# A change to a kernel

A Trainium2 kernel in raw Bass. Each change is traced through the code before it is run; then its result is given, and at the end why.

## The inputs

The reference program's inputs, by name, type and shape:

~~~text
x: float32 [16, 64, 256]
ctx_2048: float32 [16, 64, 256]
L0_xattn_w_in: float32 [192, 64]
L0_xattn_b_in: float32 [192]
L0_xattn_w_out: float32 [64, 64]
L0_xattn_b_out: float32 [64]
L0_xattn_w_ct: float32 [64, 64]
L0_xattn_b_ct: float32 [64]
L0_ffn_gate_w: float32 [8, 256]
L0_ffn_w1: float32 [8, 128, 256]
L0_ffn_w2: float32 [8, 256, 128]
L0_ffn_w3: float32 [8, 128, 256]
L0_ffn_ws1: float32 [128, 256]
L0_ffn_ws2: float32 [256, 128]
L0_ffn_ws3: float32 [128, 256]
~~~

## The kernel

This version passes the check below. Parts that the changes do not touch are left out, as marked.

~~~python
from contextlib import ExitStack
import concourse.bass as bass
from concourse import mybir
F32 = mybir.dt.float32
BF16 = mybir.dt.bfloat16
U32 = mybir.dt.uint32
ALU = mybir.AluOpType
ACT = mybir.ActivationFunctionType
P = 128
B, C, T = 16, 64, 256
PAIRS = B * C // P
HALVES = 4 * PAIRS
H, D = 8, 8
HG = 4
BAND = 64
W = P + BAND
NE, INTER = 8, 128
PARTS = 3
# ... lines 19 to 21 left out
NEG = -3.0e38
SLOTS = 5
LOADS = 3
TURNS = 2 * PARTS - 1
# ... lines 26 to 35 left out
    def wait(self, n=None, wait_ge=None):
        (wait_ge or type(self.eng).wait_ge)(self.eng, self.sem, self.base + (n or self.n))
# ... lines 38 to 45 left out
def build(nc, x, ctx_in, w_qkT, b_qk, w_vT, b_v, w_oT, b_o, w_ct, b_ct, gate_wT, w1T, w3T, w2T, ws1T, ws3T, ws2T, out):
    with ExitStack() as st:
# ... lines 48 to 54 left out
        st_ps = ps("st_ps", [P, 2, 512])
        h_ps = ps("h_ps", [P, 512])
        y_ps = ps("y_ps", [P, 512])
        pv_ps = ps("pv_ps", [P, 512])
        m_ps = ps("m_ps", [P, 512])
        q_dram = nc.dram_tensor("q_parts", (2, PARTS, D * H, T), BF16, kind="Internal").ap()
        k_dram = nc.dram_tensor("k_parts", (2, TURNS, D * H, T), BF16, kind="Internal").ap()
        wqk = sb("wqk", [P, 2, P])
        bqk = sb("bqk", [P, 2])
        wv = sb("wv", [P, P])
        bv = sb("bv", [P, 2, P])
        wo = sb("wo", [P, 2, C])
        wct = sb("wct", [P, P])
        bct = sb("bct", [P, 1])
        gw = sb("gw", [P, 2, NE])
# ... lines 70 to 72 left out
        ident = sb("ident", [P, P])
        identb = sb("identb", [P, P], BF16)
        band = sb("band", [P, 2, W])
        iota8 = sb("iota8", [P, NE])
        mhalf = sb("mhalf", [P, 1])
        zrows = sb("zrows", [PARTS, HG * T], BF16)
        xin = sb("xin", [P, T])
        xn = sb("xn", [P, T])
        stat1, mv1, ve1, nm1, rs1 = sb("stat1", [P, 6]), sb("mv1", [P, 2]), sb("ve1", [P, 1]), sb("nm1", [P, 1]), sb("rs1", [P, 1])
        parts = sb("parts", [P, 2, TURNS, T], BF16)
        rest = sb("rest", [P, 2, T])
        qs = sb("qs", [P, 4, HG, T], BF16)
# ... lines 85 to 87 left out
        mparts = sb("mparts", [P, 2, PARTS, 2 * HG], BF16)
        mrest = sb("mrest", [P, 2 * HG])
        mt = sb("mt", [PARTS * 2 * HG, 2, P], BF16)
        pt = sb("pt", [P, 2, 2, HG, W])
        v = sb("v", [P, 2, 2, H, 32])
        vnext = sb("vnext", [P, 2, P])
        o1 = sb("o1", [P, 16, 32])
        rden = sb("rden", [P, 16])
        o2 = sb("o2", [P, 16, 32])
        oT = sb("oT", [P, 2, 2 * T])
        ctx = sb("ctx", [P, T])
        xres = sb("xres", [P, T])
        y = sb("y", [P, T])
        x2 = sb("x2", [P, T])
        x2k = sb("x2k", [P, T])
        stat2, mv2, ve2, nm2, rs2 = sb("stat2", [P, 6]), sb("mv2", [P, 2]), sb("ve2", [P, 1]), sb("nm2", [P, 1]), sb("rs2", [P, 1])
        xn2 = sb("xn2", [P, T])
        xn2T = sb("xn2T", [P, 2, P])
        gT = sb("gT", [NE, P])
        gtop, gdif, gexp, gsum, grec = (sb("gtop", [P, 8]), sb("gdif", [P, NE]), sb("gexp", [P, NE]),
                                        sb("gsum", [P, 1]), sb("grec", [P, 1]))
        prob, ptop, pidx, pidf = sb("prob", [P, NE]), sb("ptop", [P, 8]), sb("pidx", [P, 8], U32), sb("pidf", [P, 2])
        pick, comb, combT, crow, cb = (sb("pick", [P, 2, NE]), sb("comb", [P, NE]), sb("combT", [NE, P]),
                                       sb("crow", [1, NE * P]), sb("cb", [P, NE * P]))
        th, u, g = sb("th", [P, 2 * P]), sb("u", [P, 2 * P]), sb("g", [P, 2, 2 * P])
        gwt = sb("gwt", [P, 2, 2, P])
        res = sb("res", [P, T])
# ... lines 115 to 121 left out
        S = {n: sem(n) for n in NAMES}
        loaded = [sem(f"loaded{j}") for j in range(4)]
        def hold(eng, sem, value):
            eng.wait_ge(sem, value).then_inc(S["held_" + HELD[eng.engine]], 1)
        def wait(eng, s, r, value, alone=False):
            i, low = r
            if value(low) > 0:
                (hold if alone or eng.engine == mybir.EngineType.SP else type(eng).wait_ge)(eng, S[s] if isinstance(s, str) else s, value(i))
        def run(eng, body, link=None, per=0):
# ... lines 131 to 140 left out
        def has_half(k):
            return 0 <= k < HALVES
        def has_pair(p):
            return 0 <= p < PAIRS
        block = st.enter_context(nc.Block())
        @block.sync
        def _(sp):
# ... lines 148 to 159 left out
            def stacks(i, low, off):
                slot = off % 4
                b, hh = slot // 2, slot % 2
# ... lines 163 to 212 left out
        def _(act):
# ... lines 214 to 225 left out
            act.dma_start(w2[:, 0:NE, :], w2T).then_inc(S["w_ffn_in"], 16)
            act.dma_start(w2[:, NE, :], ws2T).then_inc(S["w_ffn_in"], 16)
            def exp(r, j, n):
                i, low = r
                kt, g0 = n // 2, 2 * (n % 2)
                wait(act, "st_done", r, lambda i: 4 * (4 * i + j) + n + 1)
                if n == 0:
                    wait(act, "pv_done", r, lambda i: 4 * i + j - 1)
                act.activation(pt[:, j % 2, kt, g0:g0 + 2, :], st_ps[:, n % 2, 0:2 * W].rearrange("p (h w) -> p h w", h=2),
                               ACT.Exp, scale=float(D) ** -0.5).then_inc(S["exp_done"], 1)
# ... lines 236 to 244 stand in the diff
                wait(act, "hidden_ready", r, lambda i: SLOTS * (i + o) + s)
# ... lines 246 to 266 stand in the diff
                        act.copy(v[:, :, :, :, 0:D].rearrange("p a b h d -> p (a b h) d"),
                                 vnext[:, :, :].rearrange("p a (h d) -> p (a h) d", d=D)).then_inc(S["v_ready"], 1)
                    if j == 0 and tail:
                        tanh(r, -2, 3)
                    if j == 1 and tail:
                        tanh(r, -2, 4)
                    if j == 2 and mid:
# ... lines 274 to 279 stand in the diff
                    if j == 3 and mid:
# ... lines 281 to 296 stand in the diff
                    if j == 2 and mid:
                        wait(act, "x2_ready", r, lambda i: i)
                        wait(act, "res_ready", r, lambda i: i - 1)
                        act.copy(x2k[:, :], x2[:, :]).then_inc(S["x2k_ready"], 1)
            run(act, body)
        @block.gpsimd
        def _(pool):
# ... lines 304 to 323 left out
            def normalize(r, p, n, src, ve, nm, rs, dst, used):
# ... lines 325 to 328 left out
                pool.tensor_scalar(dst[:, :], src[:, :], nm[:, 0:1], rs[:, 0:1], ALU.add,
                                   ALU.mult).then_inc(S["xn_ready" if n == 1 else "xn2_ready"], 1)
            def band_cut(r, j, kt):
                wait(pool, "exp_done", r, lambda i: 4 * (4 * i + j) + 2 * kt + 2, alone=True)
                edge = BAND * (1 + kt)
                low_side = pt[:, j % 2, kt, :, 0:edge]
                high_side = pt[:, j % 2, kt, :, edge:W]
                pool.affine_select(out=low_side, in_=low_side, compare_op=ALU.is_ge, fill=0.0,
                                   base=BAND - BAND * kt, pattern=[[0, HG], [1, edge]],
                                   channel_multiplier=-1).then_inc(S["band_done"], 1)
# ... lines 339 to 350 stand in the diff
                pool.tensor_tensor(gwt[:, s % 2, :, :].rearrange("p e t -> p (e t)"), g[:, s % 2, :],
                                   cb[:, e0 * P:(e0 + 2) * P], ALU.mult).then_inc(S["gated_ready"], 1)
            def body(r):
                i, low = r
                mid, tail = has_pair(low - 1), has_pair(low - 2)
                for j in range(4):
                    here = has_half(4 * low + j)
# ... lines 358 to 384 stand in the diff
            link = Link(dve, S["dve_link"])
            dve.memset(wqk[:, :, :], 0.0).then_inc(S["zeros_ready"], 1)
            dve.memset(wv[:, :], 0.0).then_inc(S["zeros_ready"], 1)
            dve.memset(wo[:, :, :], 0.0).then_inc(S["zeros_ready"], 1)
            dve.memset(wct[:, :], 0.0).then_inc(S["zeros_ready"], 1)
            dve.memset(zrows[:, :].bitcast(U32), 0).then_inc(S["zeros_ready"], 1)
            def norm_stats(src, stat, mv, ve, nm, ready):
                link(dve.bn_stats(stat[:, :], src[:, :]))
                link.wait(wait_ge=hold)
                link(dve.bn_aggr(mv[:, :], stat[:, :]))
                link.wait()
                dve.tensor_scalar(nm[:, :], mv[:, 0:1], -1.0, None, ALU.mult)
                dve.tensor_scalar(ve[:, :], mv[:, 1:2], EPS, None, ALU.add).then_inc(S[ready], 1)
            def row_max(r, j, n):
                qt = n // 2
                wait(dve, "s_done", r, lambda i: 4 * (4 * i + j + 2) + n + 1, alone=True)
                for hd in range(2):
                    col = 2 * (2 * (n % 2) + hd) + qt
                    ins = dve.tensor_tensor_reduce(masked[:, 2 * n + hd, :], s_ps[:, n % 2, W * hd:W * hd + W], band[:, qt, :], 1.0, NEG,
                                                   ALU.add, ALU.max, mx[:, j % 2, col:col + 1])
                ins.then_inc(S["max_done"], 1)
            def max_head(r, j):
                wait(dve, "mt_done", r, lambda i: 4 * i + j + 1)
# ... lines 408 to 423 stand in the diff
                dve.transpose(o1[:, :, :].rearrange("p a b -> p (a b)"), pv_ps[:, :]).then_inc(S["pv_read"], 1)
            def divide_recip(r, b, p):
                wait(dve, "pv_read", r, lambda i: 2 * (i + p) + b + 1)
                link(dve.reciprocal(rden[:, :], o1[:, :, D]))
            def divide_back(r, b, p):
                link(dve.tensor_tensor(o2[:, :, 0:D], o1[:, :, 0:D], rden[:, :].unsqueeze(2).to_broadcast([P, 16, D]), ALU.mult))
                link.wait()
                wait(dve, "o_done", r, lambda i: i + p)
                dve.transpose(oT[:, b, :], o2[:, :, :].rearrange("p a b -> p (a b)")).then_inc(S["oT_ready"], 1)
            def hidden(r, o, s):
                n = len(experts_of(s)) * P
                wait(dve, "tanh_done", r, lambda i: SLOTS * (i + o) + s + 1)
                link(dve.scalar_tensor_tensor(out=u[:, 0:n], in0=th[:, 0:n], scalar=1.0, in1=h_ps[:, 0:n],
                                              op0=ALU.add, op1=ALU.mult))
                link.wait()
                if s == 0:
                    wait(dve, "down_done", r, lambda i: SLOTS * (i + o))
                    dst = gwt[:, 0, 0, :]
                else:
                    wait(dve, "gated_ready", r, lambda i: 4 * (i + o) + max(s - 2, 0))
# ... lines 444 to 569 stand in the diff
            def scores(r, j, n):
                slot, qt, g0 = (j + 2) % 4, n // 2, 2 * (n % 2)
                if n == 0:
                    wait(pe, loaded[slot], r, lambda i: 16 * LOADS * (i + (j + 2) // 4 + 1))
                wait(pe, "max_done", r, lambda i: 4 * (4 * i + j + 2) + n - 1)
                for hd in range(2):
                    ins = pe.matmul(s_ps[:, n % 2, W * hd:W * hd + W], qs[:, slot, g0 + hd, P * qt:P * qt + P],
                                    ks[:, slot, g0 + hd, BAND * qt:BAND * qt + W], start=True, stop=True)
                ins.then_inc(S["s_done"], 1)
            def scores_t(r, j, n):
                kt, g0 = n // 2, 2 * (n % 2)
# ... lines 581 to 596 stand in the diff
                b, hh = slot // 2, slot % 2
                wait(pe, "band_done", r, lambda i: 4 * (4 * i + j - 1) + 2 * kt + 2)
                if kt == 0:
                    wait(pe, "v_ready", r, lambda i: i + (j + 3) // 4)
                    if hh == 0:
                        wait(pe, "pv_read", r, lambda i: (4 * i + j - 1) // 2 if isinstance(i, int) else 2 * i + (j - 1) // 2)
                for gq in range(HG):
                    ins = pe.matmul(pv_ps[32 * gq:32 * gq + 32, T * hh + BAND * kt:T * hh + BAND * kt + W],
                                    v[:, kt, b, HG * hh + gq, :], pt[:, (j - 1) % 2, kt, gq, :],
                                    start=(kt == 0), stop=(kt == 1), skip_group_check=True)
                if kt == 1:
                    ins.then_inc(S["pv_done"], 1)
            def up(r, o, s):
# ... lines 610 to 615 left out
                for t, w in enumerate((w1, w3)):
                    for n, e in enumerate(es):
                        c0 = (2 * t + n) * P
                        for c in range(2):
                            ins = pe.matmul(h_ps[:, c0:c0 + P], w[:, c, e * INTER:(e + 1) * INTER], xn2T[:, c, :],
                                            start=(c == 0), stop=(c == 1))
                ins.then_inc(S["up_done"], 1)
            def down(r, o, s):
                es = experts_of(s)
                if s == 0:
                    wait(pe, "hidden_ready", r, lambda i: SLOTS * (i + o) + 1)
                    wait(pe, "res_ready", r, lambda i: i + o)
                else:
                    wait(pe, "gated_ready", r, lambda i: 4 * (i + o) + s)
                for n, e in enumerate(es):
# ... lines 631 to 748 stand in the diff
_IN = ["x", "ctx_in", "w_qkT", "b_qk", "w_vT", "b_v", "w_oT", "b_o", "w_ct", "b_ct", "gate_wT", "w1T", "w3T", "w2T",
       "ws1T", "ws3T", "ws2T"]
def kernel(x, ctx_2048, L0_xattn_w_in, L0_xattn_b_in, L0_xattn_w_out, L0_xattn_b_out, L0_xattn_w_ct, L0_xattn_b_ct,
           L0_ffn_gate_w, L0_ffn_w1, L0_ffn_w2, L0_ffn_w3, L0_ffn_ws1, L0_ffn_ws2, L0_ffn_ws3):
    import numpy as np
# ... lines 754 to 759 left out
    ins = {
# ... lines 761 to 781 left out
~~~

## The check

Each version is built for the chip and then run in the instruction-level simulator with its race detector on. The run must end, and the outputs must be finite and agree with the reference within bounds. A version can fail by a data race, a semaphore race, a deadlock, NaN or inf, wrong values, a read of memory that it has not written, or a refusal by the build. The simulator fills memory that was never written with NaN and refuses most reads of bytes that still belong to an earlier tile.

## Change 1, to the kernel above

~~~diff
--- before.py
+++ after.py
@@ -236,9 +236,9 @@
             def max_rows(r, j):
                 wait(act, "mt_done", r, lambda i: 4 * i + j + 2)
                 if has_half(4 * r[1] + j):
-                    wait(act, "st_done", r, lambda i: 4 * (4 * i + j) + 2)
+                    wait(act, "st_done", r, lambda i: 4 * (4 * i + j) + 1)
                 wait(act, "row_in", r, lambda i: 16 * (4 * i + j))
-                act.copy(mt[:, (j + 1) % 2, :], st_ps[0:PARTS * 2 * HG, 1, 2 * W:]).then_inc(S["mt_ready"], 1)
+                act.copy(mt[:, (j + 1) % 2, :], st_ps[0:PARTS * 2 * HG, 0, 2 * W:]).then_inc(S["mt_ready"], 1)
             def tanh(r, o, s):
                 n = len(experts_of(s)) * P
                 wait(act, "up_done", r, lambda i: SLOTS * (i + o) + s + 1)
@@ -246,21 +246,28 @@
                 act.activation(th[:, 0:n], h_ps[:, 0:n], ACT.Tanh, scale=0.5).then_inc(S["tanh_done"], 1)
             def body(r):
                 i, low = r
-                mid, tail = has_pair(low - 1), has_pair(low - 2)
+                mid, tail, new = has_pair(low - 1), has_pair(low - 2), has_pair(low + 1)
                 for j in range(4):
                     here = has_half(4 * low + j)
+                    if has_half(4 * low + j + 1):
+                        max_rows(r, j)
                     if here:
                         exp(r, j, 0)
-                    if j == 0 and has_pair(low + 1):
+                    if j == 3 and mid:
+                        wait(act, "gdif_ready", r, lambda i: i)
+                        act.activation(gexp[:, :], gdif[:, :], ACT.Exp, accum_out=gsum[:, :]).then_inc(S["gexp_ready"], 1)
+                        tanh(r, -1, 1)
+                    if j == 0 and new:
                         wait(act, "qk_done", r, lambda i: i + 2)
                         wait(act, "parts_out", r, lambda i: 16 * 4 * (i + 1))
                         for t in range(2):
                             act.activation(parts[:, t, 0, :], m_ps[:, T * t:T * t + T], ACT.Identity,
                                            bias=bqk[:, t:t + 1]).then_inc(S["part1_ready"], 1)
-                    if has_half(4 * low + j + 1):
-                        max_rows(r, j)
                     if here:
                         exp(r, j, 1)
+                    if j == 0 and new:
+                        wait(act, "rest_ready", r, lambda i: i + 2)
+                        act.copy(parts[:, :, 1, :], rest[:, :, :]).then_inc(S["part2_ready"], 1)
                     if j == 0 and has_pair(low):
                         wait(act, "vnext_ready", r, lambda i: i + 1)
                         wait(act, "pv_done", r, lambda i: 4 * i)
@@ -274,6 +281,9 @@
                         wait(act, "xt_done", r, lambda i: i)
                         wait(act, "up_done", r, lambda i: SLOTS * (i - 1))
                         act.copy(xn2T[:, :, :].rearrange("p c t -> p (c t)"), m_ps[:, 0:2 * P]).then_inc(S["xt_ready"], 1)
+                    if here:
+                        exp(r, j, 2)
+                    if j == 2 and mid:
                         wait(act, "gt_done", r, lambda i: i)
                         act.copy(gT[:, :], m_ps[0:NE, 0:P]).then_inc(S["gt_ready"], 1)
                         tanh(r, -1, 0)
@@ -281,16 +291,6 @@
                         wait(act, "combt_done", r, lambda i: i)
                         wait(act, "crow_in", r, lambda i: 16 * (i - 1))
                         act.copy(combT[:, :], m_ps[0:NE, 0:P]).then_inc(S["combt_ready"], 1)
-                        tanh(r, -1, 1)
-                    if here:
-                        exp(r, j, 2)
-                    if j == 0 and has_pair(low + 1):
-                        wait(act, "rest_ready", r, lambda i: i + 2)
-                        act.copy(parts[:, :, 1, :], rest[:, :, :]).then_inc(S["part2_ready"], 1)
-                    if j == 2 and mid:
-                        wait(act, "gdif_ready", r, lambda i: i)
-                        act.activation(gexp[:, :], gdif[:, :], ACT.Exp, accum_out=gsum[:, :]).then_inc(S["gexp_ready"], 1)
-                    if j == 3 and mid:
                         tanh(r, -1, 2)
                     if here:
                         exp(r, j, 3)
@@ -339,12 +339,13 @@
                 pool.affine_select(out=high_side, in_=high_side, compare_op=ALU.is_ge, fill=0.0,
                                    base=BAND + BAND * kt - edge, pattern=[[0, HG], [-1, W - edge]],
                                    channel_multiplier=1).then_inc(S["band_done"], 1)
+            def spread(r, o):
+                wait(pool, "gated_ready", r, lambda i: 4 * (i + o))
+                wait(pool, "crow_in", r, lambda i: 16 * (i + o + 1), alone=True)
+                pool.partition_broadcast(cb[:, :], crow[:, :], P).then_inc(S["cb_ready"], 1)
             def weigh(r, o, s):
                 e0 = experts_of(s)[0]
                 if s == 1:
-                    wait(pool, "gated_ready", r, lambda i: 4 * (i + o))
-                    wait(pool, "crow_in", r, lambda i: 16 * (i + o + 1), alone=True)
-                    pool.partition_broadcast(cb[:, :], crow[:, :], P).then_inc(S["cb_ready"], 1)
                     wait(pool, "cb_ready", r, lambda i: i + o + 1)
                 wait(pool, "hidden_ready", r, lambda i: SLOTS * (i + o) + s + 1)
                 wait(pool, "down_done", r, lambda i: SLOTS * (i + o) + s - 1)
@@ -358,27 +359,29 @@
                     if j == 0 and low == -1:
                         normalize(r, 1, 1, xin, ve1, nm1, rs1, xn, "v_done")
                         constants()
+                    if j == 0 and tail:
+                        weigh(r, -2, 1)
+                    if j == 1 and tail:
+                        weigh(r, -2, 3)
                     if here:
                         band_cut(r, j, 0)
-                    if j == 1 and tail:
-                        weigh(r, -2, 4)
-                    if here:
-                        band_cut(r, j, 1)
                     if j == 0 and has_pair(low + 1):
                         wait(pool, "parts_out", r, lambda i: 16 * 4 * (i + 1))
                         wait(pool, "part2_ready", r, lambda i: i + 2)
                         pool.tensor_tensor(parts[:, :, 2, :], rest[:, :, :], parts[:, :, 1, :],
                                            ALU.subtract).then_inc(S["parts_ready"], 1)
                     if j == 0 and tail:
-                        weigh(r, -2, 3)
+                        weigh(r, -2, 2)
                     if j == 1 and mid:
                         normalize(r, -1, 2, x2, ve2, nm2, rs2, xn2, "xt_done")
-                    if j == 3 and mid:
-                        weigh(r, -1, 1)
+                    if j == 1 and tail:
+                        weigh(r, -2, 4)
                     if j == 3 and has_pair(low + 2):
                         normalize(r, 2, 1, xin, ve1, nm1, rs1, xn, "v_done")
-                    if j == 3 and mid:
-                        weigh(r, -1, 2)
+                    if here:
+                        band_cut(r, j, 1)
+                    if j == 3 and mid:
+                        spread(r, -1)
             run(pool, body)
         @block.vector
         def _(dve):
@@ -408,16 +411,16 @@
                 wait(dve, "max_done", r, lambda i: 4 * (4 * i + j + 3))
                 dve.tensor_copy(mparts[:, j % 2, 0, :], mx[:, j % 2, :]).then_inc(S["head_ready"], 1)
             def max_part(r, j, step):
-                q = (j + 1) % 2
+                q = j % 2
                 if step == 0:
-                    wait(dve, "mparts_ready", r, lambda i: 4 * i + j + 1)
-                    wait(dve, "head_ready", r, lambda i: 4 * i + j + 2)
+                    wait(dve, "mparts_ready", r, lambda i: 4 * i + j + 2)
+                    wait(dve, "head_ready", r, lambda i: 4 * i + j + 3)
                     dve.tensor_tensor(mrest[:, :], mx[:, q, :], mparts[:, q, 0, :], ALU.subtract).then_inc(S["mrest_ready"], 1)
                 if step == 1:
-                    wait(dve, "mrest_ready", r, lambda i: 4 * i + j + 2)
+                    wait(dve, "mrest_ready", r, lambda i: 4 * i + j + 3)
                     dve.tensor_copy(mparts[:, q, 1, :], mrest[:, :]).then_inc(S["mid_ready"], 1)
                 if step == 2:
-                    wait(dve, "mid_ready", r, lambda i: 4 * i + j + 2)
+                    wait(dve, "mid_ready", r, lambda i: 4 * i + j + 3)
                     dve.tensor_tensor(mparts[:, q, 2, :], mrest[:, :], mparts[:, q, 1, :], ALU.subtract).then_inc(S["mparts_ready"], 1)
             def divide_turn(r, b, p):
                 wait(dve, "pv_done", r, lambda i: 4 * (i + p) + 2 * b + 2)
@@ -444,126 +447,144 @@
                     dst = g[:, s % 2, 0:n]
                 dve.scalar_tensor_tensor(out=dst, in0=u[:, 0:n], scalar=0.5, in1=h_ps[:, 2 * P:2 * P + n],
                                          op0=ALU.mult, op1=ALU.mult).then_inc(S["hidden_ready"], 1)
+            def first_rest(r):
+                wait(dve, "part1_ready", r, lambda i: 2 * (i + 2))
+                wait(dve, "parts_ready", r, lambda i: i + 1)
+                for t in range(2):
+                    ins = dve.scalar_tensor_tensor(out=rest[:, t, :], in0=m_ps[:, T * t:T * t + T],
+                                                   scalar=bqk[:, t:t + 1], in1=parts[:, t, 0, :],
+                                                   op0=ALU.add, op1=ALU.subtract)
+                ins.then_inc(S["rest_ready"], 1)
+            def part_copies(r):
+                wait(dve, "part2_ready", r, lambda i: i + 2)
+                wait(dve, "parts_out", r, lambda i: 16 * 4 * (i + 1))
+                dve.tensor_copy(parts[:, 1, PARTS:TURNS, :], parts[:, 1, 0:TURNS - PARTS, :]).then_inc(S["dup_ready"], 1)
+            def next_v(r):
+                if r[1] == -1:
+                    dve.wait_ge(S["w_v_in"], 16 * 6)
+                wait(dve, "v_done", r, lambda i: i + 2)
+                wait(dve, "v_ready", r, lambda i: i + 1)
+                dve.tensor_tensor(vnext[:, :, :].rearrange("p a d -> p (a d)"), m_ps[:, 0:2 * P],
+                                  bv[:, :, :].rearrange("p a d -> p (a d)"), ALU.add).then_inc(S["vnext_ready"], 1)
+            def gate(r):
+                wait(dve, "ctx_in", r, lambda i: 32 * i)
+                wait(dve, "ct_done", r, lambda i: i - 1)
+                wait(dve, "o_done", r, lambda i: i)
+                dve.scalar_tensor_tensor(out=y[:, :], in0=m_ps[:, 0:T], scalar=0.0, in1=ctx[:, :],
+                                         op0=ALU.max, op1=ALU.mult).then_inc(S["y_ready"], 1)
+            def residual(r):
+                if r[1] == 1:
+                    dve.wait_ge(S["w_ct_in"], 16 * 4)
+                wait(dve, "x2k_ready", r, lambda i: i - 1)
+                wait(dve, "xn2_ready", r, lambda i: i - 1)
+                wait(dve, "ct_done", r, lambda i: i)
+                dve.scalar_tensor_tensor(out=x2[:, :], in0=m_ps[:, 0:T], scalar=bct[:, 0:1], in1=xres[:, :],
+                                         op0=ALU.add, op1=ALU.add).then_inc(S["x2_ready"], 1)
+                wait(dve, "x2_ready", r, lambda i: i)
+                norm_stats(x2, stat2, mv2, ve2, nm2, "ve2_ready")
+            def result(r):
+                wait(dve, "x2k_ready", r, lambda i: i - 1)
+                wait(dve, "out_done", r, lambda i: 16 * (i - 2))
+                wait(dve, "down_done", r, lambda i: SLOTS * (i - 1))
+                dve.tensor_tensor(res[:, :], y_ps[:, 0:T], x2k[:, :], ALU.add).then_inc(S["res_ready"], 1)
             def body(r):
                 i, low = r
-                mid, tail = has_pair(low - 1), has_pair(low - 2)
+                mid, tail, new = has_pair(low - 1), has_pair(low - 2), has_pair(low + 1)
                 for j in range(4):
-                    ahead, rows = has_half(4 * low + j + 2), has_half(4 * low + j + 1)
+                    ahead = has_half(4 * low + j + 2)
                     b, p = {0: (1, -1), 3: (0, 0)}.get(j, (0, -99))
                     ends = has_pair(low + p)
-                    if rows:
-                        max_part(r, j, 0)
                     if ahead:
                         row_max(r, j, 0)
-                    if j == 0:
-                        if low == -1:
-                            dve.wait_ge(S["x_in"], 16)
-                            norm_stats(xin, stat1, mv1, ve1, nm1, "ve1_ready")
-                            dve.memset(qs[:, :, :, :].rearrange("p a b c -> p (a b c)").bitcast(U32), 0).then_inc(S["zeros_ready"], 1)
-                            dve.memset(v[:, :, :, :, :], 1.0).then_inc(S["consts_ready"], 1)
-                            dve.memset(o2[:, :, :], 1.0).then_inc(S["consts_ready"], 1)
-                            for e in range(NE):
-                                dve.memset(iota8[:, e:e + 1], float(e)).then_inc(S["consts_ready"], 1)
-                            dve.wait_ge(S["consts_ready"], 2 + NE)
-                            dve.wait_ge(S["ident_ready"], 2)
-                            dve.wait_ge(S["w_qk_in"], 16 * 8)
-                    if rows:
-                        max_part(r, j, 1)
+                    if j == 0 and low == -1:
+                        dve.wait_ge(S["x_in"], 16)
+                        norm_stats(xin, stat1, mv1, ve1, nm1, "ve1_ready")
+                        dve.memset(qs[:, :, :, :].rearrange("p a b c -> p (a b c)").bitcast(U32), 0).then_inc(S["zeros_ready"], 1)
+                        dve.memset(v[:, :, :, :, :], 1.0).then_inc(S["consts_ready"], 1)
+                        dve.memset(o2[:, :, :], 1.0).then_inc(S["consts_ready"], 1)
+                        for e in range(NE):
+                            dve.memset(iota8[:, e:e + 1], float(e)).then_inc(S["consts_ready"], 1)
+                        dve.wait_ge(S["consts_ready"], 2 + NE)
+                        dve.wait_ge(S["ident_ready"], 2)
+                        dve.wait_ge(S["w_qk_in"], 16 * 8)
+                    if j == 0 and new:
+                        first_rest(r)
+                    if j == 3 and mid:
+                        wait(dve, "gexp_ready", r, lambda i: i)
+                        link(dve.reciprocal(grec[:, :], gsum[:, :]))
                     if ends:
                         divide_turn(r, b, p)
-                    if j == 2 and tail:
-                        wait(dve, "x2k_ready", r, lambda i: i - 1)
-                        wait(dve, "out_done", r, lambda i: 16 * (i - 2))
-                        wait(dve, "down_done", r, lambda i: SLOTS * (i - 1))
-                        dve.tensor_tensor(res[:, :], y_ps[:, 0:T], x2k[:, :], ALU.add).then_inc(S["res_ready"], 1)
-                    if rows:
-                        max_part(r, j, 2)
-                    if j == 0 and has_pair(low + 1):
-                        wait(dve, "part1_ready", r, lambda i: 2 * (i + 2))
-                        wait(dve, "parts_ready", r, lambda i: i + 1)
-                        for t in range(2):
-                            ins = dve.scalar_tensor_tensor(out=rest[:, t, :], in0=m_ps[:, T * t:T * t + T],
-                                                           scalar=bqk[:, t:t + 1], in1=parts[:, t, 0, :],
-                                                           op0=ALU.add, op1=ALU.subtract)
-                        ins.then_inc(S["rest_ready"], 1)
+                    if j == 3 and mid:
+                        link.wait()
+                        link(dve.tensor_scalar(prob[:, :], gexp[:, :], grec[:, 0:1], None, ALU.mult))
+                        prob_at = link.n
+                    if ahead:
+                        row_max(r, j, 1)
+                    if j == 3 and mid:
+                        link.wait(prob_at, wait_ge=hold)
+                        link(dve.max(ptop[:, :], prob[:, :]))
+                        top_at = link.n
                     if ends:
                         divide_recip(r, b, p)
                         turned = link.n
+                    if j == 1 and mid:
+                        gate(r)
+                    if j == 2 and tail:
+                        result(r)
+                    if j == 3 and mid:
+                        link.wait(top_at, wait_ge=hold)
+                        link(dve.max_index(pidx[:, :], ptop[:, :], prob[:, :]))
+                        index_at = link.n
                     if ahead:
-                        row_max(r, j, 1)
-                    if ends:
-                        link.wait(turned)
-                        divide_back(r, b, p)
-                    if j == 0 and tail:
-                        hidden(r, -2, 3)
-                    if j == 1 and mid:
-                        wait(dve, "ctx_in", r, lambda i: 32 * i)
-                        wait(dve, "ct_done", r, lambda i: i - 1)
-                        wait(dve, "o_done", r, lambda i: i)
-                        dve.scalar_tensor_tensor(out=y[:, :], in0=m_ps[:, 0:T], scalar=0.0, in1=ctx[:, :],
-                                                 op0=ALU.max, op1=ALU.mult).then_inc(S["y_ready"], 1)
-                    if j == 1 and tail:
-                        hidden(r, -2, 4)
-                    if j == 1 and mid:
-                        if low == 1:
-                            dve.wait_ge(S["w_ct_in"], 16 * 4)
-                        wait(dve, "x2k_ready", r, lambda i: i - 1)
-                        wait(dve, "xn2_ready", r, lambda i: i - 1)
-                        wait(dve, "ct_done", r, lambda i: i)
-                        dve.scalar_tensor_tensor(out=x2[:, :], in0=m_ps[:, 0:T], scalar=bct[:, 0:1], in1=xres[:, :],
-                                                 op0=ALU.add, op1=ALU.add).then_inc(S["x2_ready"], 1)
-                        wait(dve, "x2_ready", r, lambda i: i)
-                        norm_stats(x2, stat2, mv2, ve2, nm2, "ve2_ready")
-                    if j == 2 and mid:
-                        wait(dve, "g_done", r, lambda i: i, alone=True)
-                        link(dve.max(gtop[:, :], m_ps[:, 0:NE]))
-                        turned = link.n
-                        hidden(r, -1, 0)
-                        link.wait(turned)
-                        dve.tensor_scalar(gdif[:, :], m_ps[:, 0:NE], gtop[:, 0:1], None,
-                                          ALU.subtract).then_inc(S["gdif_ready"], 1)
+                        row_max(r, j, 2)
+                    if j == 3 and mid:
+                        link.wait(index_at)
+                        link(dve.tensor_copy(pidf[:, :], pidx[:, 0:2]))
+                        float_at = link.n
                     if j == 3 and has_pair(low + 2):
                         wait(dve, "x_in", r, lambda i: 16 * (i + 3))
                         norm_stats(xin, stat1, mv1, ve1, nm1, "ve1_ready")
                     if j == 3 and mid:
-                        hidden(r, -1, 1)
-                    if ahead:
-                        row_max(r, j, 2)
-                    if j == 0 and has_pair(low + 1):
-                        wait(dve, "part2_ready", r, lambda i: i + 2)
-                        wait(dve, "parts_out", r, lambda i: 16 * 4 * (i + 1))
-                        dve.tensor_copy(parts[:, 1, PARTS:TURNS, :], parts[:, 1, 0:TURNS - PARTS, :]).then_inc(S["dup_ready"], 1)
-                        if low == -1:
-                            dve.wait_ge(S["w_v_in"], 16 * 6)
-                        wait(dve, "v_done", r, lambda i: i + 2)
-                        wait(dve, "v_ready", r, lambda i: i + 1)
-                        dve.tensor_tensor(vnext[:, :, :].rearrange("p a d -> p (a d)"), m_ps[:, 0:2 * P],
-                                          bv[:, :, :].rearrange("p a d -> p (a d)"), ALU.add).then_inc(S["vnext_ready"], 1)
-                    if j == 3 and mid:
-                        hidden(r, -1, 2)
-                    if j == 2 and mid:
-                        wait(dve, "gexp_ready", r, lambda i: i)
-                        link(dve.reciprocal(grec[:, :], gsum[:, :]))
-                        link.wait()
-                        link(dve.tensor_scalar(prob[:, :], gexp[:, :], grec[:, 0:1], None, ALU.mult))
-                        link.wait(wait_ge=hold)
-                        link(dve.max(ptop[:, :], prob[:, :]))
-                        turned = link.n
-                    if ahead:
-                        row_max(r, j, 3)
-                        max_head(r, j)
-                    if j == 2 and mid:
-                        link.wait(turned, wait_ge=hold)
-                        link(dve.max_index(pidx[:, :], ptop[:, :], prob[:, :]))
-                        link.wait()
-                        link(dve.tensor_copy(pidf[:, :], pidx[:, 0:2]))
-                        link.wait()
+                        link.wait(float_at)
                         for n in range(2):
                             link(dve.tensor_scalar(pick[:, n, :], iota8[:, :], pidf[:, n:n + 1], ptop[:, n:n + 1],
                                                    ALU.is_equal, ALU.mult))
                         link.wait()
                         wait(dve, "combt_done", r, lambda i: i - 1)
                         dve.tensor_tensor(comb[:, :], pick[:, 0, :], pick[:, 1, :], ALU.add).then_inc(S["comb_ready"], 1)
+                        hidden(r, -1, 1)
+                    if j == 1 and mid:
+                        residual(r)
+                    if ahead:
+                        row_max(r, j, 3)
+                        max_head(r, j)
+                    if ends:
+                        link.wait(turned)
+                        divide_back(r, b, p)
+                    if j == 0 and tail:
+                        hidden(r, -2, 3)
+                    if j == 1 and tail:
+                        hidden(r, -2, 4)
+                    if ahead:
+                        max_part(r, j, 0)
+                    if j == 0 and new:
+                        part_copies(r)
+                    if j == 2 and mid:
+                        hidden(r, -1, 0)
+                    if ahead:
+                        max_part(r, j, 1)
+                    if j == 0 and new:
+                        next_v(r)
+                    if j == 2 and mid:
+                        wait(dve, "g_done", r, lambda i: i, alone=True)
+                        link(dve.max(gtop[:, :], m_ps[:, 0:NE]))
+                        link.wait()
+                        dve.tensor_scalar(gdif[:, :], m_ps[:, 0:NE], gtop[:, 0:1], None,
+                                          ALU.subtract).then_inc(S["gdif_ready"], 1)
+                    if j == 3 and mid:
+                        hidden(r, -1, 2)
+                    if ahead:
+                        max_part(r, j, 2)
             run(dve, body, link, DVE_LINKS)
         @block.tensor
         def _(pe):
@@ -581,16 +602,16 @@
                 if n == 0:
                     wait(pe, "row_in", r, lambda i: 16 * (4 * i + j + 1))
                 wait(pe, "exp_done", r, lambda i: 4 * (4 * i + j) + n - 1)
-                if n == 3 and has_half(4 * r[1] + j + 1):
+                if n == 2 and has_half(4 * r[1] + j + 1):
                     wait(pe, "mt_ready", r, lambda i: 4 * i + j + 2)
                 for hd in range(2):
                     ins = pe.matmul(st_ps[:, n % 2, W * hd:W * hd + W], ks[:, j, g0 + hd, P * kt:P * kt + P],
                                     qs[:, j, g0 + hd, BAND * kt:BAND * kt + W], start=True, stop=True)
                 ins.then_inc(S["st_done"], 1)
             def turn_max(r, j):
-                wait(pe, "exp_done", r, lambda i: 4 * (4 * i + j))
+                wait(pe, "exp_done", r, lambda i: 4 * (4 * i + j) - 1)
                 wait(pe, "mparts_ready", r, lambda i: 4 * i + j + 2)
-                pe.matmul(st_ps[0:PARTS * 2 * HG, 1, 2 * W:], mparts[:, (j + 1) % 2, :, :].rearrange("p a b -> p (a b)"), identb[:, :],
+                pe.matmul(st_ps[0:PARTS * 2 * HG, 0, 2 * W:], mparts[:, (j + 1) % 2, :, :].rearrange("p a b -> p (a b)"), identb[:, :],
                           start=True, stop=True).then_inc(S["mt_done"], 1)
             def probs_v(r, j, kt):
                 slot = (j - 1) % 4
@@ -631,118 +652,142 @@
                     ins = pe.matmul(y_ps[:, 0:T], gwt[:, s % 2, n, :], w2[:, e, :],
                                     start=(s == 0), stop=(s == SLOTS - 1 and n == 1))
                 ins.then_inc(S["down_done"], 1)
+            def qk(r):
+                wait(pe, "combt_ready", r, lambda i: i - 1)
+                if r[1] == -1:
+                    pe.wait_ge(S["w_qk_in"], 16 * 8)
+                wait(pe, "xn_ready", r, lambda i: i + 2)
+                for t in range(2):
+                    ins = pe.matmul(m_ps[:, T * t:T * t + T], wqk[:, t, :], xn[:, :], start=True, stop=True)
+                ins.then_inc(S["qk_done"], 1)
+            def project_v(r):
+                wait(pe, "part1_ready", r, lambda i: 2 * (i + 2))
+                wait(pe, "rest_ready", r, lambda i: i + 2)
+                if r[1] == -1:
+                    pe.wait_ge(S["w_v_in"], 16 * 6)
+                for kt in range(2):
+                    ins = pe.matmul(m_ps[:, P * kt:P * kt + P], xn[:, P * kt:P * kt + P], wv[:, :], start=True, stop=True)
+                ins.then_inc(S["v_done"], 1)
+            def project_o(r):
+                wait(pe, "vnext_ready", r, lambda i: min(i + 2, PAIRS) if isinstance(i, int) else i + 2)
+                if r[1] == 1:
+                    pe.wait_ge(S["w_o_in"], 16 * 9)
+                wait(pe, "oT_ready", r, lambda i: 2 * i)
+                for b in range(2):
+                    for hh in range(2):
+                        ins = pe.matmul(m_ps[C * b:C * b + C, 0:T], wo[:, hh, :], oT[:, b, T * hh:T * hh + T],
+                                        start=(hh == 0), stop=(hh == 1))
+                ins.then_inc(S["o_done"], 1)
+            def project_ct(r):
+                if r[1] == 1:
+                    pe.wait_ge(S["w_ct_in"], 16 * 4)
+                wait(pe, "y_ready", r, lambda i: i)
+                pe.matmul(m_ps[:, 0:T], wct[:, :], y[:, :], start=True, stop=True).then_inc(S["ct_done"], 1)
+            def turn_x(r):
+                wait(pe, "x2_ready", r, lambda i: i)
+                wait(pe, "xn2_ready", r, lambda i: i)
+                for c in range(2):
+                    ins = pe.transpose(m_ps[:, P * c:P * c + P], xn2[:, P * c:P * c + P], ident[:, :])
+                ins.then_inc(S["xt_done"], 1)
+            def logits(r):
+                if r[1] == 1:
+                    pe.wait_ge(S["w_gate_in"], 16)
+                wait(pe, "xt_ready", r, lambda i: i)
+                for c in range(2):
+                    ins = pe.matmul(m_ps[0:NE, 0:P], gw[:, c, :], xn2T[:, c, :], start=(c == 0), stop=(c == 1))
+                ins.then_inc(S["gt_done"], 1)
+            def turn_logits(r):
+                wait(pe, "gt_ready", r, lambda i: i, alone=True)
+                pe.transpose(m_ps[:, 0:NE], gT[:, :], ident[0:NE, 0:NE]).then_inc(S["g_done"], 1)
+            def turn_comb(r):
+                wait(pe, "gdif_ready", r, lambda i: i)
+                wait(pe, "comb_ready", r, lambda i: i)
+                pe.transpose(m_ps[0:NE, 0:P], comb[:, :], ident[:, :]).then_inc(S["combt_done"], 1)
             def body(r):
                 i, low = r
-                mid, tail = has_pair(low - 1), has_pair(low - 2)
+                mid, tail, new = has_pair(low - 1), has_pair(low - 2), has_pair(low + 1)
                 for j in range(4):
                     here, ahead, rows, back = (has_half(4 * low + j + d) for d in (0, 2, 1, -1))
-                    def unit(n):
-                        if n == 1 and rows:
-                            turn_max(r, j)
+                    def s(n):
+                        if ahead:
+                            scores(r, j, n)
+                    def t(n):
                         if here:
                             scores_t(r, j, n)
-                        if ahead:
-                            scores(r, j, n)
-                    unit(0)
+                    def pv(*kts):
+                        if back:
+                            for kt in kts:
+                                probs_v(r, j, kt)
+                    if rows:
+                        turn_max(r, j)
+                    t(0)
+                    s(0)
                     if j == 0:
-                        if has_pair(low + 1):
-                            wait(pe, "combt_ready", r, lambda i: i - 1)
-                            if low == -1:
-                                pe.wait_ge(S["w_qk_in"], 16 * 8)
-                            wait(pe, "xn_ready", r, lambda i: i + 2)
-                            for t in range(2):
-                                ins = pe.matmul(m_ps[:, T * t:T * t + T], wqk[:, t, :], xn[:, :], start=True, stop=True)
-                            ins.then_inc(S["qk_done"], 1)
-                        if back:
-                            probs_v(r, 0, 0)
-                            probs_v(r, 0, 1)
-                        unit(1)
+                        if new:
+                            qk(r)
+                        s(1)
+                        t(1)
+                        pv(0, 1)
+                        s(2)
                         if tail:
                             up(r, -2, 3)
+                        t(2)
+                        s(3)
+                        if tail:
                             down(r, -2, 1)
-                        unit(2)
-                        if has_pair(low + 1):
-                            wait(pe, "part1_ready", r, lambda i: 2 * (i + 2))
-                            wait(pe, "rest_ready", r, lambda i: i + 2)
-                            if low == -1:
-                                pe.wait_ge(S["w_v_in"], 16 * 6)
-                            for kt in range(2):
-                                ins = pe.matmul(m_ps[:, P * kt:P * kt + P], xn[:, P * kt:P * kt + P], wv[:, :],
-                                                start=True, stop=True)
-                            ins.then_inc(S["v_done"], 1)
+                        t(3)
                         if tail:
                             down(r, -2, 2)
-                        unit(3)
+                        if new:
+                            project_v(r)
                     if j == 1:
-                        if back:
-                            probs_v(r, j, 0)
-                        unit(1)
+                        pv(0, 1)
+                        s(1)
+                        t(1)
                         if mid:
-                            wait(pe, "vnext_ready", r, lambda i: min(i + 2, PAIRS) if isinstance(i, int) else i + 2)
-                            if low == 1:
-                                pe.wait_ge(S["w_o_in"], 16 * 9)
-                            wait(pe, "oT_ready", r, lambda i: 2 * i)
-                            for b in range(2):
-                                for hh in range(2):
-                                    ins = pe.matmul(m_ps[C * b:C * b + C, 0:T], wo[:, hh, :], oT[:, b, T * hh:T * hh + T],
-                                                    start=(hh == 0), stop=(hh == 1))
-                            ins.then_inc(S["o_done"], 1)
+                            project_o(r)
                         if tail:
                             up(r, -2, 4)
-                        if back:
-                            probs_v(r, j, 1)
+                        s(2)
+                        t(2)
                         if mid:
-                            if low == 1:
-                                pe.wait_ge(S["w_ct_in"], 16 * 4)
-                            wait(pe, "y_ready", r, lambda i: i)
-                            pe.matmul(m_ps[:, 0:T], wct[:, :], y[:, :], start=True, stop=True).then_inc(S["ct_done"], 1)
-                        unit(2)
+                            project_ct(r)
+                        s(3)
                         if tail:
                             down(r, -2, 3)
-                        unit(3)
+                        t(3)
                     if j == 2:
+                        s(1)
+                        t(1)
                         if tail:
                             down(r, -2, 4)
-                        unit(1)
+                        s(2)
                         if mid:
-                            wait(pe, "x2_ready", r, lambda i: i)
-                            wait(pe, "xn2_ready", r, lambda i: i)
-                            for c in range(2):
-                                ins = pe.transpose(m_ps[:, P * c:P * c + P], xn2[:, P * c:P * c + P], ident[:, :])
-                            ins.then_inc(S["xt_done"], 1)
-                        if back:
-                            probs_v(r, j, 0)
+                            turn_x(r)
+                        t(2)
+                        s(3)
+                        pv(0, 1)
                         if mid:
-                            if low == 1:
-                                pe.wait_ge(S["w_gate_in"], 16)
-                            wait(pe, "xt_ready", r, lambda i: i)
-                            for c in range(2):
-                                ins = pe.matmul(m_ps[0:NE, 0:P], gw[:, c, :], xn2T[:, c, :], start=(c == 0), stop=(c == 1))
-                            ins.then_inc(S["gt_done"], 1)
+                            logits(r)
                             up(r, -1, 0)
-                        if back:
-                            probs_v(r, j, 1)
+                        t(3)
                         if mid:
-                            wait(pe, "gt_ready", r, lambda i: i, alone=True)
-                            pe.transpose(m_ps[:, 0:NE], gT[:, :], ident[0:NE, 0:NE]).then_inc(S["g_done"], 1)
-                        unit(2)
-                        unit(3)
+                            turn_logits(r)
+                    if j == 3:
                         if mid:
                             down(r, -1, 0)
-                    if j == 3:
-                        unit(1)
+                            up(r, -1, 1)
+                        s(1)
+                        t(1)
+                        pv(0, 1)
+                        s(2)
+                        t(2)
                         if mid:
-                            wait(pe, "gdif_ready", r, lambda i: i)
-                            wait(pe, "comb_ready", r, lambda i: i)
-                            pe.transpose(m_ps[0:NE, 0:P], comb[:, :], ident[:, :]).then_inc(S["combt_done"], 1)
-                            up(r, -1, 1)
-                        if back:
-                            probs_v(r, j, 0)
-                            probs_v(r, j, 1)
-                        unit(2)
+                            turn_comb(r)
+                        s(3)
                         if mid:
                             up(r, -1, 2)
-                        unit(3)
+                        t(3)
             pe.wait_ge(S["ident_ready"], 2)
             run(pe, body)
 DVE_LINKS = 21
~~~

### Trace

1. Hunks in order.
- ACT: `max_rows` reads `st_ps` bank 0 columns 384..511 instead of bank 1, waits `st_done` one lower, and moves to the head of each step. `gexp`, tanh 1 and 2, part 2 and exp 2 move.
- Pool: `spread` leaves `weigh`; the weighs, `normalize` and `band_cut` are reordered.
- DVE: `max_part` uses slot `j % 2`, counts one higher and runs under `ahead`. The router tail moves from j=2 to j=3, and blocks become functions.
- PE: `scores_t` waits for `mt_ready` at n=2. `turn_max` writes bank 0, waits for `exp_done` at `4k - 1`, and heads the step. The rest is reordered.

2. Does `max_part` use the right slot and counts? Let k = 4·low + j. At k=-2 `max_head` fills `mparts[:, 0, 0]`, making `head_ready` 1 = k+3; step 0 wants k+3. `mparts_ready` ends at k+3 and the next part waits for its own k+2. `turn_max(k)` wants k+2 and reads slot (j+1)%2, filled at step k-1. `max_head(k)` overwrites slot j%2 after `mt_done` k+1, that is, after `turn_max(k-1)`, its last reader. Slots and counts agree.

3. DVE links: two `norm_stats` give 4, two divides 4, five `hidden` 5, gtop 1, and the router 7 (reciprocal, prob, ptop, index, pidf, two picks). The sum is 21 = `DVE_LINKS`. `prob_at`, `top_at`, `index_at` and `float_at` are each taken straight after their producer, so each consumer waits for it. This matters because the Trainium skill on VectorE says a same-engine read after write is not safe without a semaphore.

4. Deadlock, j=0 in the middle. PE: turn, t0, s0, qk, s1, t1, pv, s2, up3, t2, s3, down1, t3, down2, v. s2 needs `row_max` 0; s3 needs `row_max` 1, which follows `first_rest` (needing part 1 after qk) and `divide_turn` (needing pv). Both lie earlier on PE. `down1` needs `weigh(-2,1)`, first on Pool, whose `cb` was spread at the last j=3. `down2` needs `weigh(-2,2)`, behind part 2, which needs `rest_ready`. `next_v` needs `project_v` and the v copy; the copy needs pv. No printed cycle.

5. j=1: `gate` sits between `row_max` 1 and 2 and needs `o_done`; PE issues `project_o` after s1 and t1. `residual` needs `project_ct`, before s3. Pool's `weigh(-2,4)` needs `hidden(-2,4)`, after `row_max` 3, and delays only `band_cut` 1, first needed by PE at j=2. j=2: `result` needs `down(-2,4)`, before s2. `logits` needs `xn2T`, copied after exp 1. No printed cycle here either.

6. j=3: pv with hh=0 wants `pv_read` 2i+1, supplied by `divide_turn` after `row_max` 0 and the `gexp` reciprocal; neither needs that pv. `turn_comb` needs comb, after `row_max` 2, and s2 precedes it. exp 3 follows tanh 2, which needs `up(-1,2)`, before t3. SP's order is in left-out lines; the printed waits close without it.

7. `m_ps` hand-over: qk waits for `combt_ready`, v for part 1 and rest, o for vnext, ct for y, `turn_x` for x2, `logits` for xt, `turn_logits` for gt, `turn_comb` for gdif. Every write follows the former reader. `spread` waits for `gated_ready` 4(i-1), all weighs of the pair before, so `cb` is not overwritten early.

8. `st_ps` bank 0 at a middle k. `turn_max(k)` and t0 write after `exp_done` 4k-1, so exp 2 of half k-1 has read bank 0. `max_rows(k)` reads after `st_done` 4k+1, so t0 is finished. t2 waits for `mt_ready` k+2 and exp 0. The next `turn_max(k+1)` is then behind t2(k) on PE, which already waited for this copy. The middle case closes, and at the end k=30 still has t2's guard.

9. Does the first trip have that guard? At k=-1 (low=-1, j=3), `has_half(-1)` is false, so there is no `scores_t`. PE issues `turn_max(-1)` and s0..s3 for half 1. ACT runs `max_rows(-1)`: after `mt_done` 1 it reads `st_ps[0:24, 0, 384:]` and raises `mt_ready` to 1. At k=0 PE's first instruction is `turn_max(0)`, which writes the same bytes. Its `exp_done` threshold is -1, and `if value(low) > 0` drops such a wait. The other is `mparts_ready` 2.

10. Does `mparts_ready` 2 imply that the ACT copy is finished? It comes from `max_part` at k=-1: `mparts_ready` 1, `head_ready` 2, then mrest and mid, all DVE. `max_head` there wants `mt_done` 0 (dropped) and `max_done` 8, from `row_max` and PE scores. None of these waits for `mt_ready`. `scores` waits for `loaded[1]`, and `norm_stats` for `x_in` 32; both are SP loads whose place relative to the row DMA is left out, so no order through them is printed. The wait that would cover it, `row_in` 16 in t0(0), comes after `turn_max(0)`. Before the change the turn came in `unit(1)`, after t0, and was covered.

11. So ACT's read at k=-1 and PE's write at k=0 meet on bank 0, partitions 0..23, columns 384..511, with no printed order. Queues are separate, and the Trainium skill on PSUM requires two engines on one bank and quadrant to be guarded by a semaphore. In time the copy probably finishes well before, so values may survive, but the detector looks for ordering.

12. Weighing: counts, links, `m_ps` and the step order close. The one open place is the prologue pair `max_rows(-1)` / `turn_max(0)`; only a hidden SP order could close it. The forecast is a data race reported there, ahead of any value error.

Verdict before the run: it fails with a data race (chance of passing: 33 in 100).

### Result

The version failed with a data race.

~~~text
PsumBankConflict: PSUM bank conflict (core 0): PE WRITE(st_ps) and the earlier Activation READ(st_ps) both use PSUM bank 2, partitions 0-31, and nothing orders them: the earlier instruction is Activation instruction #24 and engine PE is only synchronized with Activation instructions through #23.
Prior Instruction I-381 : ACT TensorCopy wait:S[mt_done]>=1 out=[dt.bfloat16@mt_set:[[256, 24], [1, 128]]] in=[dt.float32@st_ps_set+384:[[1024, 24], [1, 128]]]  update:S[mt_ready]++1
Current Instruction I-2400 :  PE Matmult wait:S[mparts_ready]>=2 out=[dt.float32@st_ps_set+384:[[1024, 24], [1, 128]]] in=[dt.bfloat16@identb_set:[[128, 128], [1, 128]], dt.bfloat16@mparts_set+24:[[48, 128], [1, 24]]] start_tensor_calc=True stop_tensor_calc=True tile_size=(128, 32) tile_position=(0, 0)  update:S[mt_done]++1
~~~

## Trying a fix

Steps 9 to 11 found this fault: I-381 is `max_rows(-1)`, I-2400 is `turn_max(0)`, and `mparts_ready` 2 leaves PE synchronized only through Activation #23. The repair must supply `mt_ready` k + 1 in `turn_max(k)`, before the matmul overwrites bank 2.

~~~diff
--- before.py
+++ after.py
@@ -611,4 +611,5 @@
             def turn_max(r, j):
                 wait(pe, "exp_done", r, lambda i: 4 * (4 * i + j) - 1)
+                wait(pe, "mt_ready", r, lambda i: 4 * i + j + 1)
                 wait(pe, "mparts_ready", r, lambda i: 4 * i + j + 2)
                 pe.matmul(st_ps[0:PARTS * 2 * HG, 0, 2 * W:], mparts[:, (j + 1) % 2, :, :].rearrange("p a b -> p (a b)"), identb[:, :],
~~~

At k = 0 the new wait asks for `mt_ready` 1, which the copy at k = -1 raises; at k = -1 the threshold is 0 and is dropped. At later halves `scores_t` at n = 2 of half k - 1 has already waited for the same count, so no new cycle arises. The remaining risk is a second fault behind this one, since the change reorders four engines and the order on SP is left out. Chance of passing: 80 in 100.

The patched version passed the check.

The run confirms the cause: one wait in `turn_max` clears the conflict, and no second fault shows. The patched version was not run on a chip. The patch cures the fault: it orders PE behind the copy that raises `mt_ready` and keeps all of change 1. It gives up only the overlap of that first copy with the next turn, since later halves already had the guard.

## Why change 1 failed

The deciding rule is the message's, and the Trainium skill's PSUM page agrees: engines that share a bank and quadrant need a semaphore between them.

Before the change, `unit(0)` ran `scores_t(r, 0, 0)` first, and its `row_in` wait likely ordered PE behind the copy; the row's DMA is in left-out lines. A chip has nothing ordering the pair either: an overlap would raise `PSUM_COLLISION` and could corrupt the maxima. Whether they overlap in time is not run.

The trace in hindsight. The forecast was right. Step 9 decided it, by running the first two trips by hand; step 10 tested the remaining wait on DVE's counts. One detail of step 1 is wrong, without effect on the verdict: `tanh(r, -1, 2)` does not move past an exp, since it stands between exp 2 and exp 3 in both versions. Step 10 left open whether SP's loads give an order, and step 6 set SP's left-out order aside; the message settles the first. The patched version, which adds one wait only, settles for the simulator the deadlock and hand-over doubts of steps 4 to 7. The trace named no second fault, and the run showed none.

To carry over. When a step of a software pipeline is moved ahead of another on its engine, list the waits it used to inherit from that neighbour, and run the first trips, where thresholds at or below zero drop out and guarded neighbours are skipped.
